# A change to a kernel

A Trainium2 kernel in raw Bass. Each change is traced through the code before it is run; then its result is given, and at the end why.

## The inputs

From the reference program:

~~~python
kernel_name = 'mk_vit_tower_d1_tok_img768_r4_afa6cb'
~~~

The reference program's inputs, by name, type and shape:

~~~text
x: float32 [8, 3, 128, 128]
L0_tok_ln_gamma: float32 [3840]
L0_tok_ln_beta: float32 [3840]
L0_tok_w: float32 [3840, 192]
L0_tok_b: float32 [192]
L0_attn_qkv_w: float32 [576, 192]
L0_attn_qkv_b: float32 [576]
L0_attn_out_w: float32 [192, 192]
L0_attn_out_b: float32 [192]
L0_ffn_router_w: float32 [8, 192]
L0_ffn_w1: float32 [8, 192, 768]
L0_ffn_b1: float32 [8, 768]
L0_ffn_w2: float32 [8, 768, 192]
L0_ffn_b2: float32 [8, 192]
~~~

## The kernel

This version passes the check below. Parts that the changes do not touch are left out, as marked.

~~~python
from contextlib import ExitStack
import concourse.bass as bass
from concourse import mybir
F32 = mybir.dt.float32
F32R = mybir.dt.float32r
U32 = mybir.dt.uint32
ALU = mybir.AluOpType
ACT = mybir.ActivationFunctionType
AX_X = mybir.AxisListType.X
P = 128
PATCH = 16
LN_EPS = 1e-5
# ... lines 13 to 15 left out
def vit_tower(nc, x, tok_gamma, tok_beta, tok_w, tok_b, qkv_w, qkv_b, out_w, out_b,
              router_w, w1, b1, w2, b2, out):
    B, C, IMG, _ = x.shape
    D = tok_w.shape[1]
    E, _, F = w1.shape
    GRID = IMG // PATCH
    S = GRID * GRID
    T = B * S
    TT = T // P
    HD = D // HEADS
    NK = S // STRIDE
    SHIFTS = 5
    FEAT = SHIFTS * C * PATCH * PATCH
    QR = PATCH // 2
    REM = D - P
# ... lines 31 to 41 left out
    with ExitStack() as ctx:
        def sb(name, shape, dt=F32):
            return ctx.enter_context(nc.sbuf_tensor(name, shape, dt))
        def sem(name):
            return ctx.enter_context(nc.semaphore(name))
# ... lines 47 to 79 left out
        merge = sb("merge", [P, (2 * C + 4) * D])
# ... lines 81 to 87 left out
        halo = sb("halo", [P, 4 * T])
        x_halo = halo[:, 0:2 * T].rearrange("p (k t) -> p k t", k=2)
        sq_halo = halo[:, 2 * T:].rearrange("p (k t) -> p k t", k=2)
        W1H, W1L, W1R, W2S = 0, F, 2 * F, 3 * F
        wsplit = [sb(f"wsplit{i}", [P, 3 * F + FC * 2 * D], F32R) for i in range(2)]
        wlmh = wsplit[1][:, 0:NX * LMH].rearrange("p (k n) -> p k n", k=NX)
        stage0 = sb("stage0", [P, STAGE])
        staged = [stage0[:, :], early[:, 0:STAGE]]
        mcol = sb("mcol", [P, 2, 2])
        u_bias = sb("u_bias", [P, 2, D])
        u_sum, bias_row = u_bias[:, 0], u_bias[:, 1]
        tokb_row = sb("tokb_row", [1, D])
        outb_row = sb("outb_row", [P, D])
        st4 = sb("st4", [P, 6, TT])
        h_raw = sb("h", [P, TT * D])
        h = h_raw[:, :].rearrange("p (t d) -> p t d", t=TT)
        pick = h_raw[:, 0:2 * HALO].rearrange("p (k n) -> p k n", k=2)
        t_a = sb("t_a", [P, TT, D])
        beta_part = t_a[:, 0]
        raw = sb("raw", [P, 9 * 2 * P])
        wraw = raw[0:WROWS, :].rearrange("p (n d) -> p n d", n=9)
        wat = sb("wat", [P, 3, SPAN], F32R)
        b1raw = sb("b1raw", [E * FC, P])
        b1t = sb("b1t", [P, E * FC])
        bqk = sb("bqk", [P, 4])
        bias_v = sb("bias_v", [P, 2])
        const_row = sb("const_row", [P, D])
        bn = sb("bn", [P, 2, TT, 6])
# ... lines 116 to 121 stand in the diff
                 for a in (stage0[:, 0:TT * 2 * P], stage0[:, TT * 2 * P:2 * TT * 2 * P], norm[:, :])]
        nt = sb("nt", [P, 4, T], F32R)
        G, TG = 2, 2 * P
        vv = shifted[:, 0:TT * 2 * D].rearrange("p (t s n) -> p t s n", t=TT, s=2)
        qk_prod = shifted[:, TT * 2 * D:TT * 2 * D + G * 4 * TG].rearrange("p (g s k t) -> p g s k t", g=G, s=2, k=2)
        vbd = shifted[:, TT * 5 * D:TT * 5 * D + B * D].rearrange("p (b n) -> p b n", b=B)
        part_sum = [a.rearrange("p (r t n) -> p r t n", r=2, t=2) for a in (halo[:, 4 * D:8 * D], raw[:, 8 * D:12 * D])]
        PROWS = HEADS * (NK + 2)
        ptsb = halo[0:PROWS, 3 * T:4 * T]
        qt = sq[:, 0, :, :]
        kbd_a = sq[:, 1, 1, :].rearrange("p (i g k) -> p i g k", i=G, g=8)
        near_t = sq[:, 1, 0, :].rearrange("p (g t) -> p g t", g=G)
        sq_part = sq[:, 2, 1, :]
        b2_rows = sq[:, 0:2].rearrange("p a b t -> p (a b t)")[:, 0:E * D]
        kbd_b = sq[:, 2, 0, 0:B * 4 * NK].rearrange("p (i g k) -> p i g k", i=G, g=4)
        NS = NK + 2
        sc = sb("sc", [P, TT, HEADS, NS])
        pr = sb("pr", [P, TT, HEADS, NS])
        mx = sb("mx", [P, TT, HEADS])
        den = sb("den", [P, TT, HEADS])
        rden = sb("rden", [P, TT, HEADS])
        ao = merge[:, 0:TT * 2 * P].rearrange("p (t n) -> p t n", t=TT)
        aot = big_r[:, 0:4 * T].rearrange("p (k t) -> p k t", k=4)
        h2 = merge[:, TT * 2 * P:TT * (2 * P + D)].rearrange("p (t n) -> p t n", t=TT)
        acc = h2
        n2t = big_r[:, 4 * T:8 * T].rearrange("p (k t) -> p k t", k=4)
        g_hi = big_r[:, 8 * T:12 * T].rearrange("p (k t) -> p k t", k=4)
        g_lo = big_r[:, 12 * T:16 * T].rearrange("p (k t) -> p k t", k=4)
        NG = 4
        gf = early[:, STAGE:STAGE + NG * T].rearrange("p (k t) -> p k t", k=NG)
        lg = sb("lg", [P, TT, E])
        top = sb("top", [P, TT, 8])
        topi = sb("topi", [P, TT, 8], U32)
        topf = sb("topf", [P, TT, 8])
        oh = sb("oh", [P, 2, TT, E])
        gs = sb("gs", [P, 4, TT])
        gates = sb("gates", [P, TT, E])
        lgt = halo[0:E, T:2 * T]
        d_gb, d_halo_w, d_tokb, d_rows, d_small, d_bqk, d_out = (
            sem(n) for n in ("d_gb", "d_halo_w", "d_tokb", "d_rows", "d_small", "d_bqk", "d_out"))
        d_img = [sem(f"d_img{c}") for c in range(C)]
        d_wsh = [[sem(f"d_wsh{half}_{s}") for s in range(SHIFTS)] for half in range(2)]
        d_stage = [sem("d_stage0"), sem("d_stage1")]
        s_first_cols = sem("s_first_cols")
        d_prev = [sem(f"d_prev{t}") for t in range(TT)]
        c_edge, c_pick, c_halo0, c_gath0, c_pool, c_band, c_shiftm, c_ones, c_mask, c_euler = (
            sem(n) for n in ("c_edge", "c_pick", "c_halo0", "c_gath0", "c_pool", "c_band", "c_shiftm", "c_ones",
                             "c_mask", "c_euler"))
        s_gbps, s_gb0, s_gb, s_picked, s_m, s_mw, s_gather = (
            sem(n) for n in ("s_gbps", "s_gb0", "s_gb", "s_picked", "s_m", "s_mw", "s_gather"))
        s_tile = [sem(f"s_tile{c}") for c in range(C)]
        s_xt, s_xhi, s_xlo, s_xsq = (sem(n) for n in ("s_xt", "s_xhi", "s_xlo", "s_xsq"))
        s_ht, s_hcopy, s_hedge, s_hhi, s_hlo, s_hsq = (
            sem(n) for n in ("s_ht", "s_hcopy", "s_hedge", "s_hhi", "s_hlo", "s_hsq"))
        s_merge, s_scaled, s_whi, s_wlo = (sem(n) for n in ("s_merge", "s_scaled", "s_whi", "s_wlo"))
        s_wdup, s_watps, s_wathi, s_watlo = (sem(n) for n in ("s_wdup", "s_watps", "s_wathi", "s_watlo"))
        s_beta, s_bias, s_emb, s_sumsq, s_meansq = (sem(n) for n in ("s_beta", "s_bias", "s_emb", "s_sumsq", "s_meansq"))
# ... lines 179 to 185 stand in the diff
        s_mask, s_maskx, s_prod, s_nearps, s_nearsb, s_sps, s_mx, s_sub, s_exp, s_rden = (
            sem(n) for n in ("s_mask", "s_maskx", "s_prod", "s_nearps", "s_nearsb", "s_sps", "s_mx", "s_sub", "s_exp", "s_rden"))
        s_ptps, s_pt, s_pv, s_nvp, s_nv, s_pvn, s_ao, s_aodup = (
            sem(n) for n in ("s_ptps", "s_pt", "s_pv", "s_nvp", "s_nv", "s_pvn", "s_ao", "s_aodup"))
        s_vbias, s_row, s_hrow, s_at, s_ahi, s_alo, s_op, s_h2 = (
            sem(n) for n in ("s_vbias", "s_row", "s_hrow", "s_at", "s_ahi", "s_alo", "s_op", "s_h2"))
        s_n2t, s_n2hi, s_n2lo = (sem(n) for n in ("s_n2t", "s_n2hi", "s_n2lo"))
        s_rl, s_rlsb, s_rt, s_gsub, s_gexp, s_gtop, s_gidx, s_gate = (
            sem(n) for n in ("s_rl", "s_rlsb", "s_rt", "s_gsub", "s_gexp", "s_gtop", "s_gidx", "s_gate"))
        d_b2, s_b2add = (sem(n) for n in ("d_b2", "s_b2add"))
        s_mm1, s_gelu, s_ghi, s_glo, s_mm2 = (sem(n) for n in ("s_mm1", "s_gelu", "s_ghi", "s_glo", "s_mm2"))
        s_w1hi, s_w2hi, s_w1m, s_w1lo, s_w2lo = (
            sem(n) for n in ("s_w1hi", "s_w2hi", "s_w1m", "s_w1lo", "s_w2lo"))
        s_evl, s_acc, s_dve = (sem(n) for n in ("s_evl", "s_acc", "s_dve"))
        block = ctx.enter_context(nc.Block())
        XB = [1, 2, 3, 4, 5, 6]
        HB = [1, 2, 3, 4]
        WB = [5, 0, 6, 5]
        EMB0, SQB, UB, BETAB = 1, 6, 0, 7
        NTB, QB, KB, VB, VRB, NB, SB = (6, 5), (2, 4), (1, 3), (6, 5), (1, 6, 3, 5), (2, 4), (0, 7)
        PTB, PVB, ATB, OB, N2B = (2, 4), (0, 7), (1, 6), (2, 4), (3, 5)
        RB, VBB, RTB = 7, 3, 6
        EARLY = 3
        IDLE = 2
        LAG = 3
        HPB = [0, 1, 2, 3]
        AB = [4, 5, 6, 7]
# ... lines 213 to 221 left out
        def pieces(first, last):
            cut = first + (last - first) // 16 * 16
            return [(first, cut)] + [(cut, last)] * (cut < last)
# ... lines 225 to 270 left out
        def small_dmas(sp):
            def every(ap):
                return ap.unsqueeze(0).broadcast_to([P, ap.shape[0]])
# ... lines 274 to 278 left out
            for n, (o, m) in enumerate(((0, P), (P, REM), (D, P), (D + P, REM))):
                sp.dma_start(bqk[0:m, n:n + 1], qkv_b[o:o + m].unsqueeze(1),
                             allow_slow_non_contiguous=True).then_inc(d_bqk, 16)
            for rows, n, o in ((slice(0, P), 0, 2 * D), (slice(0, REM), 1, 2 * D + P), (slice(REM, P), 1, 2 * D + P)):
                sp.dma_start(bias_v[rows, n:n + 1], qkv_b[o:o + rows.stop - rows.start].unsqueeze(1),
                             allow_slow_non_contiguous=True).then_inc(d_bqk, 16)
        SMALL_DMAS, BQK_DMAS = 4, 7
        def triple(dst, x_of, w_of, x_stationary, first=True, last=True):
            order = ((0, 0), (0, 1), (1, 0), (2, 2), (3, 2)) if x_stationary else \
                ((0, 0), (1, 0), (0, 1), (2, 2), (3, 2))
            for n, (a, b) in enumerate(order):
                lhs, rhs = (x_of(a), w_of(b)) if x_stationary else (w_of(b), x_of(a))
                mm = nc.tensor.matmul(dst, lhs, rhs, start=(first and n == 0), stop=(last and n == 4))
            return mm
        def high_products(dst, x_of, w_of, x_stationary=False, first=True):
            for n, (a, b) in enumerate(((0, 0), (0, 1), (2, 2))):
                lhs, rhs = (x_of(a), w_of(b)) if x_stationary else (w_of(b), x_of(a))
                nc.tensor.matmul(dst, lhs, rhs, start=(first and n == 0), stop=False)
# ... lines 297 to 313 left out
        def _(sp):
# ... lines 315 to 322 left out
            for half in range(2):
                for s in range(SHIFTS):
                    lo = half * P + OFF[s]
                    first, last = max(0, lo), min(2 * P, lo + P)
                    for a, z in pieces(first, last):
# ... lines 328 to 338 left out
            sp.dma_start(tokb_row[:], tok_b.unsqueeze(0)).then_inc(d_tokb, 16)
# ... lines 340 to 350 left out
            sp.dma_start(b2_rows, b2.rearrange("e d -> (e d)").unsqueeze(0).broadcast_to([P, E * D])).then_inc(d_b2, 16)
# ... lines 352 to 362 left out
        def _(pool):
# ... lines 364 to 380 left out
            for k in range(2):
                for first, count, base, per in ((0, QR, 0, PATCH), (C * QR, QR, 1 - PATCH, PATCH),
                                                 (64, PATCH, k * (PATCH - P), 1)):
                    to = pick[:, k, first:first + C * count].rearrange("p (c n) -> p c n", c=C)
                    nc.gpsimd.affine_select(out=to, in_=to, compare_op=ALU.not_equal, fill=1.0, base=base,
                                            pattern=[[0, C], [-per, count]], channel_multiplier=1).then_inc(c_pick, 1)
# ... lines 387 to 389 left out
            for to, first, across, count in ((sides, 0, [[0, 2], [C * QR, 2]], QR),
# ... lines 391 to 393 left out
                then(nc.gpsimd.affine_select(out=to, in_=to, compare_op=ALU.is_ge, fill=0.0, base=-first,
                                             pattern=[[-a, n] for a, n in across] + [[-count, C]],
                                             channel_multiplier=1))
                then(nc.gpsimd.affine_select(out=to, in_=to, compare_op=ALU.is_ge, fill=0.0, base=first + count - 1,
                                             pattern=across + [[count, C]], channel_multiplier=-1))
# ... lines 399 to 428 left out
                                         base=0, pattern=[[-8, 16]], channel_multiplier=1))
            then(nc.gpsimd.affine_select(out=group[:], in_=group[:], compare_op=ALU.is_ge, fill=0.0,
                                         base=7, pattern=[[8, 16]], channel_multiplier=-1))
            then(nc.gpsimd.tensor_tensor(group8[:], group[:, 0:8], group[:, 8:16], ALU.add))
            then(nc.gpsimd.memset(tri[:], 0.0))
            then(nc.gpsimd.affine_select(out=tri[:], in_=tri[:], compare_op=ALU.is_ge, fill=NEG,
                                         base=0, pattern=[[-1, NK], [1, 8]], channel_multiplier=0))
            then(nc.gpsimd.tensor_tensor(tri_p[:], tri[:],
                                         group8[:, :].unsqueeze(1).broadcast_to([P, NK, 8]), ALU.mult))
            then(nc.gpsimd.memset(near[:], 0.0))
            then(nc.gpsimd.affine_select(out=near[:], in_=near[:], compare_op=ALU.not_equal, fill=NEG,
                                         base=0, pattern=[[-1, 2], [-8, 16]], channel_multiplier=1))
            then(nc.gpsimd.affine_select(out=near[:, 1], in_=near[:, 1], compare_op=ALU.not_equal, fill=NEG,
                                         base=0, pattern=[[-S, 16]], channel_multiplier=1))
            for e in range(E):
                nc.gpsimd.memset(iota_e[:, e:e + 1], float(e)).then_inc(c_mask, 1)
            pool.wait_ge(s_wlo, 2 * C + 1)
            pool.wait_ge(s_beta, 1)
            nc.gpsimd.memset(vv[0:1, :, 1], 0.0).then_inc(s_first_cols, 1)
            nc.gpsimd.memset(qk_prod[:, :, 1, :, 0:1], 0.0).then_inc(s_first_cols, 1)
            def rstd(which, g):
                pool.wait_ge(s_ve, which * G + g + 1)
                nc.gpsimd.tensor_tensor(rs[:, which, 2 * g:2 * g + 2], ve[:, which, 2 * g:2 * g + 2],
                                        neg_half[:, 0:2], ALU.pow).then_inc(s_rs, 1)
            pool.wait_ge(c_ones, 3)
            for g in range(G):
                ts = slice(2 * g, 2 * g + 2)
# ... lines 456 to 467 stand in the diff
            def near_values(g):
                ts = slice(2 * g, 2 * g + 2)
                pool.wait_ge(s_exp, g + 1)
                for s in range(2):
                    nc.gpsimd.tensor_tensor(part_sum[g][:, s].rearrange("p t (g d) -> p t g d", d=HD),
                                            vv[:, ts, s].rearrange("p t (g d) -> p t g d", d=HD),
                                            pr[:, ts, :, NK + s].unsqueeze(3).broadcast_to([P, 2, HEADS, HD]),
                                            ALU.mult).then_inc(s_nvp, 1)
                pool.wait_ge(s_nvp, 2 * g + 2)
                nc.gpsimd.tensor_tensor(part_sum[g][:, 0], part_sum[g][:, 0], part_sum[g][:, 1],
                                        ALU.add).then_inc(s_nv, 1)
            for g in range(G):
                pool.wait_ge(s_vtok, 2 * g + 2)
                for t in (2 * g, 2 * g + 1):
                    pool.wait_ge(d_prev[t], 16 * len(pieces(1, P)))
                near_values(g)
            pool.wait_ge(s_nv, G)
            rstd(1, 0)
            rstd(1, 1)
            pool.wait_ge(s_n2lo, G)
            split_low_w1(pool, 1, 1)
            pool.wait_ge(c_euler, 1)
            pool.wait_ge(s_gsub, 1)
            nc.gpsimd.tensor_tensor(gs[:, 1], euler[:], gs[:, 0], ALU.pow).then_inc(s_gexp, 1)
            pool.wait_ge(s_glo, 2)
            split_low_w2(pool, 1, 1)
            with pool.Fori(1, E // 2) as i:
# ... lines 495 to 497 left out
        def _(act):
# ... lines 499 to 534 left out
            copy(wlmh[:, 0:2 * C, D:D + 2].rearrange("p (h c) k -> p h c k", h=2),
                 mcol[:, :, :].unsqueeze(2).broadcast_to([P, 2, C, 2])).then_inc(s_mw, 1)
# ... lines 537 to 539 left out
            for c in range(C):
                nc.scalar.activation(w_sum[:, 1, c], wsh[:, 0, 1, c * D:(c + 1) * D], ACT.Copy,
                                     scale=gb[:, 1, 0, c:c + 1]).then_inc(s_scaled, 1)
# ... lines 543 to 567 left out
            nc.scalar.activation(st4[:, 1], ps[:, BETAB, 400:400 + 2 * TT:2], ACT.Copy,
                                 scale=1.0 / FEAT).then_inc(s_meansq, 1)
            act.wait_ge(s_mask, 2)
            copy(mask_x[:], mask[:, :].unsqueeze(1).unsqueeze(1).broadcast_to([P, 2, HEADS, NS])).then_inc(s_maskx, 1)
            act.wait_ge(d_stage[0], 16 * STAGE_DMAS)
            split_high(0, 0)
            split_high(0, 1)
            small_high(3)
            copy(b1t[:], ps[:, WB[3], 400:400 + E * FC]).then_inc(s_wathi, 1)
            def high_parts(g, ps_ready, banks, dst, done):
                act.wait_ge(ps_ready, g + 1)
                copy(dst[:, 0:4:2, g * TG:(g + 1) * TG],
                     ps[:, banks[g], :].rearrange("p (k t) -> p k t", k=2)).then_inc(done, 1)
            def transposed_q(g):
                cols = slice(g * TG, (g + 1) * TG)
                act.wait_ge(s_qt, g + 1)
                nc.scalar.activation(qt[:, 0, cols], ps[:, QB[g], 0:TG], ACT.Identity,
                                     bias=bqk[:, 0:1]).then_inc(s_qtsb, 1)
                nc.scalar.activation(qt[0:REM, 1, cols], ps[0:REM, QB[g], TG:2 * TG], ACT.Identity,
                                     bias=bqk[0:REM, 1:2]).then_inc(s_qtsb, 1)
            def values(g):
                act.wait_ge(s_tok, 2 * g + 2)
                copy(vv[:, 2 * g:2 * g + 2, 0], ps[:, VB[g], 0:2 * D].rearrange("p (t n) -> p t n", t=2)).then_inc(s_vtok, 2)
            def near_rows(g):
                act.wait_ge(s_nearps, g + 1)
                copy(near_t[:, g], ps[:, NB[g], 0:TG]).then_inc(s_nearsb, 1)
            def exponentials(g):
                act.wait_ge(s_sub, g + 1)
                nc.scalar.activation(pr[:, 2 * g:2 * g + 2], sc[:, 2 * g:2 * g + 2], ACT.Exp,
                                     scale=float(HD) ** -0.5).then_inc(s_exp, 1)
            def transposed_p(g):
                act.wait_ge(s_ptps, g + 1)
# ... lines 600 to 608 stand in the diff
            act.wait_ge(d_bqk, 16 * BQK_DMAS)
            transposed_q(0)
            last_columns_again(0, 1, n1)
            high_parts(1, s_nt, NTB, nt, s_nhi)
            values(0)
            act.wait_ge(s_emb, G)
            act.wait_ge(d_stage[1], 16 * STAGE_DMAS)
            split_high(1, 0)
            split_high(1, 1)
            near_rows(0)
            transposed_q(1)
            exponentials(0)
            values(1)
            near_rows(1)
            transposed_p(0)
            split_high(1, 2)
            exponentials(1)
            split_high(1, 3)
            transposed_p(1)
            for g in range(G):
                act.wait_ge(s_ao, g + 1)
                copy(ao[:, 2 * g:2 * g + 2, D:], ao[:, 2 * g:2 * g + 2, P:D]).then_inc(s_aodup, 1)
                high_parts(g, s_at, ATB, aot, s_ahi)
            nc.scalar.activation(table_in[:], neg_half[:, 0:1], ACT.Gelu)
            for g in range(G):
                last_columns_again(1, g, n2)
                high_parts(g, s_n2t, N2B, n2t, s_n2hi)
            def pair(i, last, first=False):
                for j in range(2 * FC):
                    k, f, slot = i * (2 * FC) + j, j % FC, j // FC
                    act.wait_ge(s_mm1, k + 1)
                    nc.scalar.activation(gf[:, j % NG], ps[:, HPB[j % 4], :], ACT.Gelu,
                                         bias=b1t[:, bass.ds(k, 1)]).then_inc(s_gelu, 1)
                    act.wait_ge(s_gelu, k + 1)
                    copy(g_hi[:, j % NG], gf[:, j % NG]).then_inc(s_ghi, 1)
                    if last and slot == 1 or first and slot == 0:
# ... lines 645 to 649 left out
            pair(0, False, first=True)
# ... lines 651 to 654 left out
        def _(pe):
# ... lines 656 to 665 left out
            def warm(count):
                for _ in range(count):
# ... lines 668 to 775 left out
            for k in range(2):
                beta_product(gb_halo[0:HALO, k], w_halo[0:HALO, k])
            pe.wait_ge(d_tokb, 16)
            beta_product(band[0:1, BAND0 - 1:BAND0 + 1], tokb_row[:]).then_inc(s_beta, 1)
            pe.wait_ge(s_hhi, 1)
            pe.wait_ge(s_hlo, 1)
            pe.wait_ge(s_mw, 2)
            chunk(2 * C, (0, 1))
            chunk(2 * C + 1, (0, 1))
            pe.wait_ge(s_first, 1)
            pe.wait_ge(s_betapart, 1)
            for k in range(2):
                nc.tensor.matmul(ps[:, BETAB, k * D:(k + 1) * D], first_rows[:, k:k + 1].broadcast_to([P, P]), beta_part,
                                 start=True, stop=True)
            for t in range(TT):
                mm = nc.tensor.matmul(ps[:, BETAB, 400 + 2 * t:402 + 2 * t], sq_part[:, t * P:(t + 1) * P],
                                      first_rows[:, 0:1].broadcast_to([P, 2]), start=True, stop=True)
            mm.then_inc(s_beta, 1)
            chunk(2 * C - 1, (0, 1))
            chunk(2 * C, (2, 3))
            chunk(2 * C + 1, (2, 3))
            chunk(2 * C - 1, (2, 3))
            pe.wait_ge(s_watlo, 1)
            small_transposes(3)
            def transposes(g, src, ready, count, banks, done, again=None):
                for r in range(2):
                    for n in range(2):
                        t = 2 * g + n
# ... lines 804 to 810 stand in the diff
            def nx(cols):
                return lambda a: nt[:, a, cols]
            def wx_(cols):
                return lambda b: wat[:, b, cols]
            def transposed_q(g):
                cols = slice(g * TG, (g + 1) * TG)
                triple(ps[:, QB[g], 0:TG], nx(cols), wx_(slice(0, P)), False)
                triple(ps[0:REM, QB[g], TG:2 * TG], nx(cols), wx_(slice(P, D)), False).then_inc(s_qt, 1)
            def transposed_k(g):
                cols = slice(g * TG, (g + 1) * TG)
                triple(ps[:, KB[g], 0:TG], nx(cols), wx_(slice(D, D + P)), False)
                triple(ps[0:REM, KB[g], TG:2 * TG], nx(cols), wx_(slice(D + P, 2 * D)), False).then_inc(s_kt, 1)
            def values(t):
                own = slice(t * P, (t + 1) * P)
                triple(ps[:, VB[t // 2], t % 2 * D:(t % 2 + 1) * D], nx(own), wx_(slice(2 * D, 3 * D)), True).then_inc(s_tok, 1)
            def repeated_v(t):
                pe.wait_ge(s_vtok, t // 2 * 2 + 2)
                pe.wait_ge(s_prod, t // 2 * 4 + 4)
                for n in range(2):
                    mm = nc.tensor.matmul(ps[0:PROWS, VRB[t], n * D:(n + 1) * D],
                                          sel[:, n].rearrange("p g s -> p (g s)"), vv[:, t, 0], start=True, stop=True)
                mm.then_inc(s_vps, 1)
            def masks(g):
                pe.wait_ge(s_maskx, 1)
                nc.tensor.matmul(ps[:, SB[g], 0:2 * HEADS * NS], ident, mask_x[:, :].rearrange("p t g s -> p (t g s)"),
                                 start=True, stop=False)
            def scores_of(g):
                return ps[:, SB[g], 0:2 * HEADS * NS].rearrange("p (t g s) -> p t g s", t=2, s=NS)
# ... lines 839 to 862 left out
            def keep_busy(count, bank=N2B[1]):
                for _ in range(count):
                    nc.tensor.matmul(ps[:, bank, :], wat[:, 0, 0:P], wat[:, 0, 0:512], start=True, stop=True)
            def transposed_p(g):
                pe.wait_ge(s_exp, g + 1)
                for n in range(2):
                    mm = nc.tensor.transpose(ps[0:PROWS, PTB[g], n * P:(n + 1) * P],
                                             pr[:, 2 * g + n].rearrange("p g s -> p (g s)"), ident)
                mm.then_inc(s_ptps, 1)
            def strided_values(g):
                pe.wait_ge(s_vbd, 2 * g + 2)
                pe.wait_ge(s_pt, g + 1)
                for b in range(4 * g, 4 * g + 4):
                    n = b // 2 % 2
                    mm = nc.tensor.matmul(ps[b % 2 * S:(b % 2 + 1) * S, PVB[g], n * D:(n + 1) * D],
                                          ptsb[:, b * S:(b + 1) * S], vbd[0:PROWS, b], start=True, stop=True)
                mm.then_inc(s_pv, 1)
            def projection(g):
                own = [slice((2 * g + n) * P, (2 * g + n + 1) * P) for n in range(2)]
                w = wx_(slice(OUT0, OUT0 + D))
                pe.wait_ge(s_ahi, g + 1)
                high_products(ps[:, OB[g], 0:D], lambda a: aot[:, a, own[0]], w, True)
                pe.wait_ge(s_alo, g + 1)
                low_products(ps[:, OB[g], 0:D], lambda a: aot[:, a, own[0]], w, True)
                triple(ps[:, OB[g], D:2 * D], lambda a: aot[:, a, own[1]], w, True).then_inc(s_op, 1)
            pe.wait_ge(s_meansq, 1)
            pe.wait_ge(s_watlo, 2)
            pe.wait_ge(s_bias, 1)
            pe.wait_ge(s_watlo, 3)
            masks(0)
# ... lines 893 to 899 stand in the diff
            high_products(ps[:, QB[0], 0:TG], nx(first_half), wx_(slice(0, P)))
            high_products(ps[:, KB[0], 0:TG], nx(first_half), wx_(slice(D, D + P)))
            pe.wait_ge(s_nlo, 1)
            low_products(ps[:, QB[0], 0:TG], nx(first_half), wx_(slice(0, P)))
            triple(ps[0:REM, QB[0], TG:2 * TG], nx(first_half), wx_(slice(P, D)), False).then_inc(s_qt, 1)
            low_products(ps[:, KB[0], 0:TG], nx(first_half), wx_(slice(D, D + P)))
            triple(ps[0:REM, KB[0], TG:2 * TG], nx(first_half), wx_(slice(D + P, 2 * D)), False).then_inc(s_kt, 1)
            pe.wait_ge(s_t2, TT)
            pe.wait_ge(s_watlo, 4)
            pe.wait_ge(s_wathi, 5)
            pe.wait_ge(d_bqk, 16 * BQK_DMAS)
            for n, (col, part) in enumerate(((0, 0), (0, 1), (1, 2))):
                mm = nc.tensor.matmul(ps[:, VBB, 0:D], bias_v[:, col:col + 1].broadcast_to([P, P]),
# ... lines 913 to 919 stand in the diff
            pe.wait_ge(s_nhi, 2)
            pe.wait_ge(s_nlo, 2)
            transposed_q(1)
            near_scores(0)
            pe.wait_ge(s_row, 1)
            transposed_k(1)
            values(2)
            values(3)
            strided_scores(1)
            near_by_heads(1)
            repeated_v(0)
            repeated_v(1)
            transposed_p(0)
            near_scores(1)
            strided_values(0)
# ... lines 935 to 945 stand in the diff
            def layer1(i, j):
                ws = wsplit[j // FC]
                c0 = (j % FC) * P
                if j % FC == 0:
                    pe.wait_ge(s_w1m, i * 2 + j // FC + 1)
                    pe.wait_ge(s_w1lo, i * 2 + j // FC + 1)
                triple(ps[:, HPB[j % 4], :], lambda a: n2t[:, a, :],
                       lambda b: ws[:, offs[b] + c0:offs[b] + c0 + P], False).then_inc(s_mm1, 1)
            def layer2(i, j):
                f, slot = j % FC, j // FC
                w2c = wsplit[slot][:, W2S + f * 2 * D:W2S + (f + 1) * 2 * D]
                if f == 0:
                    pe.wait_ge(s_w2lo, i * 2 + slot + 1)
                pe.wait_ge(s_glo, i * (2 * FC) + j + 1)
                for t in range(TT):
                    tok = slice(t * P, (t + 1) * P)
                    if f == 0:
                        pe.wait_ge(s_acc, (i * 2 + slot) * TT + t + 1)
                    nc.tensor.matmul(ps[:, AB[t], 0:2 * D], g_hi[:, j % NG, tok], w2c,
                                     start=(f == 0), stop=False)
                    nc.tensor.matmul(ps[:, AB[t], D:2 * D], g_lo[:, j % NG, tok], w2c[:, D:],
# ... lines 967 to 973 stand in the diff
                router = ps[0:E, RB, cols], lambda a: n2t[:, a, cols], wx_(slice(ROUT0, ROUT0 + E))
                chunk0 = ps[:, HPB[0], cols], router[1], lambda b: wsplit[0][:, offs[b]:offs[b] + P]
                high_products(*router)
                high_products(*chunk0)
                pe.wait_ge(s_n2lo, g + 1)
                low_products(*router).then_inc(s_rl, 1)
                mm = low_products(*chunk0)
                if g == 1:
# ... lines 982 to 988 stand in the diff
                        mm.then_inc(s_mm1, 1)
            pe.wait_ge(s_rlsb, 1)
            for t in range(TT):
                mm = nc.tensor.transpose(ps[:, RTB, t * E:(t + 1) * E], lgt[:, t * P:(t + 1) * P], ident[0:E, 0:E])
            mm.then_inc(s_rt, 1)
            def last_layer2(fs):
                i = E // 2 - 1
                for t in range(TT):
                    tok = slice(t * P, (t + 1) * P)
                    for f in fs:
                        j = FC + f
                        w2c = wsplit[1][:, W2S + f * 2 * D:W2S + (f + 1) * 2 * D]
                        if t == 0:
                            pe.wait_ge(s_glo, i * (2 * FC) + j + 1)
                        if f == 0:
                            pe.wait_ge(s_acc, (E - 1) * TT + t + 1)
                        dst = ps[:, AB[t], 0:D]
                        nc.tensor.matmul(dst, g_hi[:, j % NG, tok], w2c[:, 0:D], start=(f == 0), stop=False)
                        nc.tensor.matmul(dst, g_hi[:, j % NG, tok], w2c[:, D:], start=False, stop=False)
                        nc.tensor.matmul(dst, g_lo[:, j % NG, tok], w2c[:, D:], start=False,
                                         stop=(f == FC - 1)).then_inc(s_mm2, 1)
            def steps(i, last):
                for j in range(2 * FC):
                    if j % FC == FC - 1 and not (last and j >= FC):
                        layer2(i, j)
                    if j + LAG < 2 * FC:
                        layer1(i, j + LAG)
# ... lines 1016 to 1030 left out
        def _(dve):
# ... lines 1032 to 1073 left out
            def merge(half, c, s):
# ... lines 1075 to 1078 left out
                if s == 0:
                    nc.vector.tensor_scalar(dst, src, gam, None, ALU.mult).then_inc(s_merge, 1)
                else:
# ... lines 1082 to 1085 left out
                    nc.vector.scalar_tensor_tensor(out=dst, in0=src, scalar=gam, in1=dst,
                                                   op0=ALU.mult, op1=ALU.add).then_inc(s_merge, 1)
            def merge_halo(k):
                nc.vector.tensor_scalar(wm_halo[0:HALO, k], w_halo[0:HALO, k], gb_halo[0:HALO, k, 0:1],
                                        None, ALU.mult).then_inc(s_merge, 1)
# ... lines 1091 to 1107 left out
            tt(picked[0:HALO], ps[0:HALO, UB, 0:60].rearrange("p (k j n) -> p k j n", k=2, j=2),
               column[0:HALO].unsqueeze(2).broadcast_to([HALO, 2, 2, SHIFTS * C]), ALU.mult).then_inc(s_picked, 1)
# ... lines 1110 to 1146 left out
            def patch_statistics(g):
                ts = slice(2 * g, 2 * g + 2)
                dve.wait_ge(s_emb, g + 1)
                link(nc.vector.tensor_scalar(st4[:, 0, ts].unsqueeze(2), ps[:, EMB0 + 2 * g:EMB0 + 2 * g + 2, D:D + 1],
                                             -1.0 / FEAT, None, ALU.mult))
                dve.wait_ge(s_meansq, 1)
                link(tt(st4[:, 2, ts], st4[:, 0, ts], st4[:, 0, ts], ALU.mult))
                link(tt(st4[:, 3, ts], st4[:, 1, ts], st4[:, 2, ts], ALU.subtract))
                nc.vector.tensor_scalar(st4[:, 4, ts], st4[:, 3, ts], LN_EPS, None, ALU.add).then_inc(s_stat, 1)
            def less_mean(g):
                for t in (2 * g, 2 * g + 1):
                    nc.vector.scalar_tensor_tensor(out=t_a[:, t], in0=u_sum, scalar=st4[:, 0, t:t + 1],
                                                   in1=ps[:, EMB0 + t, HIGH0:LMH], op0=ALU.mult,
# ... lines 1160 to 1164 left out
            def embedding(g):
                dve.wait_ge(s_pow, g + 1)
                for t in (2 * g, 2 * g + 1):
                    dve.wait_ge(s_t2, t + 1)
                    nc.vector.scalar_tensor_tensor(out=h[:, t], in0=t_a[:, t], scalar=st4[:, 5, t:t + 1],
                                                   in1=bias_row, op0=ALU.mult, op1=ALU.add).then_inc(s_h, 1)
            def statistics(which, g, src, ready, count):
                for t in (2 * g, 2 * g + 1):
                    dve.wait_ge(ready, count(t))
                    nc.vector.bn_stats(bn[:, which, t], src[:, t]).then_inc(s_bn, 1)
                for t in (2 * g, 2 * g + 1):
                    dve.wait_ge(s_bn, which * TT + t + 1)
                    nc.vector.bn_aggr(mv[:, which, t], bn[:, which, t]).then_inc(s_mv, 1)
                dve.wait_ge(s_mv, which * TT + 2 * g + 2)
                nc.vector.tensor_scalar(ve[:, which, 2 * g:2 * g + 2].unsqueeze(2), mv[:, which, 2 * g:2 * g + 2, 1:2],
                                        LN_EPS, None, ALU.add).then_inc(s_ve, 1)
            def normalised(which, g, src, dst):
                dve.wait_ge(s_rs, which * G + g + 1)
                for t in (2 * g, 2 * g + 1):
                    nc.vector.tensor_scalar(dst[:, t, 0:D], src[:, t], mv[:, which, t, 0:1],
                                            rs[:, which, t:t + 1], ALU.subtract, ALU.mult).then_inc(s_n, 1)
            def low_parts(g, hi_ready, banks, dst, done):
                dve.wait_ge(hi_ready, g + 1)
                cols = slice(g * TG, (g + 1) * TG)
                tt(dst[:, 1:4:2, cols], ps[:, banks[g], :].rearrange("p (k t) -> p k t", k=2),
                   dst[:, 0:4:2, cols].bitcast(F32), ALU.subtract).then_inc(done, 1)
            def key_blocks(g):
                dve.wait_ge(d_bqk, 16 * BQK_DMAS)
                dve.wait_ge(s_kt, g + 1)
                for kbd, m, n, gs_ in ((kbd_a, P, 0, 8), (kbd_b, REM, 1, 4)):
                    keys = ps[0:m, KB[g], n * TG:(n + 1) * TG:STRIDE]
                    nc.vector.scalar_tensor_tensor(
                        out=kbd[0:m, g], in0=keys.unsqueeze(1).broadcast_to([m, gs_, 4 * NK]),
                        scalar=bqk[0:m, 2 + n:3 + n],
                        in1=head_of_row[0:m, 0:gs_].unsqueeze(2).broadcast_to([m, gs_, 4 * NK]),
                        op0=ALU.add, op1=ALU.mult).then_inc(s_kbd, 1)
            patch_statistics(0)
            dve.wait_ge(s_bias, 1)
            less_mean(0)
            with_low_weights(0)
# ... lines 1205 to 1211 stand in the diff
            with_low_weights(1)
            embedding(1)
            statistics(0, 1, h, s_h, lambda t: t + 1)
            normalised(0, 1, h, n1)
            key_blocks(0)
            def near_products(g):
                dve.wait_ge(s_first_cols, 2)
                dve.wait_ge(s_qtsb, 2 * g + 2)
                for n, m in enumerate((P, REM)):
                    for s in range(2):
                        nc.vector.scalar_tensor_tensor(
                            out=qk_prod[0:m, g, s, n, s:TG], in0=ps[0:m, KB[g], n * TG:(n + 1) * TG - s],
                            scalar=bqk[0:m, 2 + n:3 + n], in1=qt[0:m, n, g * TG + s:(g + 1) * TG],
                            op0=ALU.add, op1=ALU.mult).then_inc(s_prod, 1)
            def v_blocks(n):
                dve.wait_ge(s_vps, n + 1)
                tt(vbd[0:PROWS, 2 * n:2 * n + 2].rearrange("p b (g d) -> p b g d", d=HD),
                   ps[0:PROWS, VRB[n], 0:2 * D].rearrange("p (b g d) -> p b g d", b=2, d=HD),
                   head_of_key[0:PROWS, :].unsqueeze(1).unsqueeze(3).broadcast_to([PROWS, 2, HEADS, HD]),
                   ALU.mult).then_inc(s_vbd, 1)
            def scores(g):
                ts = slice(2 * g, 2 * g + 2)
                dve.wait_ge(s_sps, g + 1)
                from_pe = ps[:, SB[g], 0:2 * HEADS * NS].rearrange("p (t g s) -> p t g s", t=2, s=NS)
                nc.vector.tensor_reduce(mx[:, ts], from_pe, AX_X, ALU.max).then_inc(s_mx, 1)
                dve.wait_ge(s_mx, g + 1)
                tt(sc[:, ts], from_pe, mx[:, ts].unsqueeze(3).broadcast_to([P, 2, HEADS, NS]),
# ... lines 1239 to 1244 left out
            def outputs(g):
# ... lines 1246 to 1253 left out
                tt(ao[:, ts, 0:D].rearrange("p t (g d) -> p t g d", d=HD),
                   acc_g[:, 1].rearrange("p t (g d) -> p t g d", d=HD),
                   rden[:, ts].unsqueeze(3).broadcast_to([P, 2, HEADS, HD]), ALU.mult).then_inc(s_ao, 1)
            near_products(0)
            low_parts(1, s_nhi, NTB, nt, s_nlo)
# ... lines 1259 to 1272 left out
            low_parts(0, s_ahi, ATB, aot, s_alo)
# ... lines 1274 to 1282 left out
            low_parts(1, s_ahi, ATB, aot, s_alo)
            normalised(1, 0, h2, n2)
            residual(1)
            low_parts(0, s_n2hi, N2B, n2t, s_n2lo)
            normalised(1, 1, h2, n2)
            low_parts(1, s_n2hi, N2B, n2t, s_n2lo)
# ... lines 1289 to 1297 left out
            def their_experts():
# ... lines 1299 to 1302 left out
                iota3 = iota_e[:, :].unsqueeze(1).broadcast_to([P, TT, E])
                for n in range(2):
                    link(tt(oh[:, n], iota3, topf[:, :, n:n + 1].broadcast_to([P, TT, E]), ALU.is_equal))
            def gate_values():
# ... lines 1307 to 1309 left out
                link(tt(gs[:, 3], gs[:, 1], gs[:, 2], ALU.mult))
                for n in range(2):
                    link(tt(oh[:, n], oh[:, n], gs[:, 2 + n].unsqueeze(2).broadcast_to([P, TT, E]), ALU.mult))
                tt(gates[:], oh[:, 0], oh[:, 1], ALU.add).then_inc(s_gate, 1)
                dve.wait_ge(s_gate, 1)
            def add_bias(e, t):
# ... lines 1316 to 1318 left out
                nc.vector.scalar_tensor_tensor(out=acc[:, t], in0=b2_rows[:, bass.ds(e * D, D)],
                                               scalar=gates[:, t, bass.ds(e, 1)], in1=acc[:, t],
                                               op0=ALU.mult, op1=ALU.add).then_inc(s_b2add, 1)
# ... lines 1322 to 1324 left out
            def add_last_expert():
                e = E - 1
                for t in range(TT):
                    dve.wait_ge(s_b2add, e * TT + t + 1)
                    dve.wait_ge(s_mm2, e * (FC * TT) + (FC - 2) * TT + 2 * t + 2)
                    nc.vector.scalar_tensor_tensor(out=acc[:, t], in0=ps[:, AB[t], 0:D],
                                                   scalar=gates[:, t, e:e + 1], in1=acc[:, t],
                                                   op0=ALU.mult, op1=ALU.add).then_inc(s_acc, 1)
            def add_expert(e):
                for t0 in range(0, TT, 2):
                    for t in (t0, t0 + 1):
                        dve.wait_ge(s_b2add, e * TT + t + 1)
                        dve.wait_ge(s_mm2, e * (FC * TT) + (FC - 1) * TT + t + 1)
                        nc.vector.scalar_tensor_tensor(out=t_a[:, t], in0=ps[:, AB[t], 0:D],
                                                       scalar=gates[:, t, bass.ds(e, 1)], in1=acc[:, t],
                                                       op0=ALU.mult, op1=ALU.add).then_inc(s_evl, 1)
                    for t in (t0, t0 + 1):
                        dve.wait_ge(s_evl, e * TT + t + 1)
                        nc.vector.scalar_tensor_tensor(out=acc[:, t], in0=ps[:, AB[t], D:2 * D],
                                                       scalar=gates[:, t, bass.ds(e, 1)], in1=t_a[:, t],
                                                       op0=ALU.mult, op1=ALU.add).then_inc(s_acc, 1)
            def pair(i, last, first=False):
                for slot in range(2):
                    for j in range(LAG, FC + LAG):
# ... lines 1349 to 1355 left out
                        if first and slot == 0 and j == LAG:
# ... lines 1357 to 1367 left out
            pair(0, False, first=True)
# ... lines 1369 to 1390 left out
~~~

## The check

Each version is built for the chip and then run in the instruction-level simulator with its race detector on. The run must end, and the outputs must be finite and agree with the reference within bounds. A version can fail by a data race, a semaphore race, a deadlock, NaN or inf, wrong values, a read of memory that it has not written, or a refusal by the build. The simulator fills memory that was never written with NaN and refuses most reads of bytes that still belong to an earlier tile. The race detector takes semaphore waits and drains, with what follows from them, as order. Queue order serves between TensorE's matmuls and transposes, except in the row-tile case below; on another engine it does not order a compute instruction's write after an earlier compute instruction's read, whatever the distance. It also counts as data races, when nothing orders them, two engines on one PSUM bank and 32-partition quadrant, reads included; two matmuls from different row tiles of one tiling mode into one bank and quadrant; and two Pool instructions in which different Q7 cores both read or both write the same 16 partitions, the cores being counted from each operand's start partition. A wait on an engine's compute instruction covers its earlier compute instructions. Most reads of SBUF or PSUM bytes last written under another tensor's name are refused, padding included.

## Change 1, to the kernel above

~~~diff
--- before.py
+++ after.py
@@ -116,6 +116,8 @@
         mv = sb("mv", [P, 2, TT, 2])
         ve = sb("ve", [P, 2, TT])
         rs = sb("rs", [P, 2, TT])
+        minus_mean = sb("minus_mean", [P, 2])
+        shift0 = sb("shift0", [P, 2])
         norm = sb("norm", [P, TT * 2 * P])
         n1 = n2 = norm[:, :].rearrange("p (t n) -> p t n", t=TT)
         tiles = [a.rearrange("p (w q x) -> p w q x", w=GRID, q=QR)
@@ -179,7 +181,8 @@
         s_first, s_betapart, s_sqpart = (sem(n) for n in ("s_first", "s_betapart", "s_sqpart"))
         s_stat, s_pow = (sem(n) for n in ("s_stat", "s_pow"))
         s_t1, s_t2, s_h = (sem(n) for n in ("s_t1", "s_t2", "s_h"))
-        s_bn, s_mv, s_ve, s_rs, s_n, s_ndup = (sem(n) for n in ("s_bn", "s_mv", "s_ve", "s_rs", "s_n", "s_ndup"))
+        s_bn, s_mv, s_ve, s_rs, s_n, s_ndup, s_shift = (
+            sem(n) for n in ("s_bn", "s_mv", "s_ve", "s_rs", "s_n", "s_ndup", "s_shift"))
         s_nt, s_nhi, s_nlo = (sem(n) for n in ("s_nt", "s_nhi", "s_nlo"))
         s_qt, s_qtsb, s_kt, s_kbd = (sem(n) for n in ("s_qt", "s_qtsb", "s_kt", "s_kbd"))
         s_vps, s_vbd, s_tok, s_vtok = (sem(n) for n in ("s_vps", "s_vbd", "s_tok", "s_vtok"))
@@ -456,12 +459,19 @@
                 pool.wait_ge(s_stat, g + 1)
                 nc.gpsimd.tensor_tensor(st4[:, 5, ts], st4[:, 4, ts], neg_half[:, ts], ALU.pow).then_inc(s_pow, 1)
                 if g == 0:
+                    pool.wait_ge(s_mv, 2)
+                    nc.gpsimd.tensor_scalar(minus_mean[:].unsqueeze(2), mv[:, 0, 0:2, 0:1], -1.0, None,
+                                            ALU.mult).then_inc(s_shift, 1)
                     rstd(0, 0)
+                    pool.wait_ge(s_rs, 1)
+                    pool.wait_ge(s_shift, 1)
+                    nc.gpsimd.tensor_tensor(shift0[:], minus_mean[:], rs[:, 0, 0:2], ALU.mult).then_inc(s_shift, 1)
             rstd(0, 1)
             pool.wait_ge(s_nlo, G)
             split_low_w1(pool, 0, 0)
             split_low_w2(pool, 0, 0)
-            pool.wait_ge(s_n, TT)
+            pool.wait_ge(s_n, 2)
+            pool.wait_ge(s_ndup, 4)
             pool.wait_ge(s_row, 1)
             nc.gpsimd.tensor_tensor(h[:, :, :], h[:, :, :], const_row[:, :].unsqueeze(1).broadcast_to([P, TT, D]),
                                     ALU.add).then_inc(s_hrow, 1)
@@ -600,9 +610,14 @@
                 copy(ptsb[:, g * TG:(g + 1) * TG], ps[0:PROWS, PTB[g], 0:TG]).then_inc(s_pt, 1)
             def last_columns_again(which, g, dst):
                 for t in (2 * g, 2 * g + 1):
-                    act.wait_ge(s_n, which * TT + t + 1)
+                    act.wait_ge(s_n, which * TT + t - 1)
                     copy(dst[:, t, D:], dst[:, t, P:D]).then_inc(s_ndup, 1)
-            last_columns_again(0, 0, n1)
+            act.wait_ge(s_rs, 1)
+            act.wait_ge(s_shift, 2)
+            for first in (0, P):
+                for t in range(2):
+                    nc.scalar.activation(n1[:, t, D if first else 0:] if first else n1[:, t, 0:D], h[:, t, first:D], ACT.Identity,
+                                         bias=shift0[:, t:t + 1], scale=rs[:, 0, t:t + 1]).then_inc(s_ndup, 1)
             high_parts(0, s_nt, NTB, nt, s_nhi)
             split_high(0, 2)
             split_high(0, 3)
@@ -804,7 +819,7 @@
                         if r == 0:
                             pe.wait_ge(ready, count(t))
                         elif again:
-                            pe.wait_ge(again, count(t))
+                            pe.wait_ge(s_ndup, again(t))
                         mm = nc.tensor.transpose(ps[:, banks[g], r * TG + n * P:r * TG + (n + 1) * P],
                                                  src[:, t, r * P:(r + 1) * P], ident)
                 mm.then_inc(done, 1)
@@ -893,7 +908,7 @@
             masks(1)
             for _ in range(IDLE):
                 nc.tensor.matmul(ps[:, NTB[0], :], xh[:, 0, 0:P], xh[:, 0, :], start=True, stop=True)
-            transposes(0, n1, s_n, lambda t: t + 1, NTB, s_nt, s_ndup)
+            transposes(0, n1, s_ndup, lambda t: t + 1, NTB, s_nt, lambda t: t + 3)
             pe.wait_ge(s_t2, 2)
             first_half = slice(0, TG)
             pe.wait_ge(s_nhi, 1)
@@ -913,7 +928,7 @@
                                       wat[:, part, OUT0:OUT0 + D].bitcast(F32), start=(n == 0), stop=(n == 2))
             mm.then_inc(s_vbias, 1)
             values(0)
-            transposes(1, n1, s_n, lambda t: t + 1, NTB, s_nt, s_ndup)
+            transposes(1, n1, s_n, lambda t: t - 1, NTB, s_nt, lambda t: t + 3)
             values(1)
             strided_scores(0)
             near_by_heads(0)
@@ -935,11 +950,11 @@
             repeated_v(2)
             repeated_v(3)
             transposed_p(1)
-            transposes(0, ao, s_ao, lambda t: t // 2 + 1, ATB, s_at, s_aodup)
+            transposes(0, ao, s_ao, lambda t: t // 2 + 1, ATB, s_at, lambda t: t // 2 + 1)
             strided_values(1)
             projection(0)
             pe.wait_ge(s_vbd, TT)
-            transposes(1, ao, s_ao, lambda t: t // 2 + 1, ATB, s_at, s_aodup)
+            transposes(1, ao, s_ao, lambda t: t // 2 + 1, ATB, s_at, lambda t: t // 2 + 1)
             keep_busy(3)
             projection(1)
             offs = (W1H, W1L, W1R)
@@ -967,7 +982,7 @@
                                      start=False, stop=(f == FC - 1)).then_inc(s_mm2, 1)
             pe.wait_ge(s_w1m, 1)
             pe.wait_ge(s_w1lo, 1)
-            transposes(0, n2, s_n, lambda t: TT + t + 1, N2B, s_n2t, s_ndup)
+            transposes(0, n2, s_n, lambda t: TT + t - 1, N2B, s_n2t, lambda t: TT + t + 3)
             for g in range(G):
                 cols = slice(g * TG, (g + 1) * TG)
                 pe.wait_ge(s_n2hi, g + 1)
@@ -982,7 +997,7 @@
                     mm.then_inc(s_mm1, 1)
                 for j in range(1, EARLY):
                     if (g, j) == (0, 1):
-                        transposes(1, n2, s_n, lambda t: TT + t + 1, N2B, s_n2t, s_ndup)
+                        transposes(1, n2, s_n, lambda t: TT + t - 1, N2B, s_n2t, lambda t: TT + t + 3)
                     mm = triple(ps[:, HPB[j], cols], lambda a: n2t[:, a, cols],
                                 lambda b: wsplit[0][:, offs[b] + j * P:offs[b] + (j + 1) * P], False)
                     if g == 1:
@@ -1205,7 +1220,6 @@
             embedding(0)
             statistics(0, 0, h, s_h, lambda t: t + 1)
             patch_statistics(1)
-            normalised(0, 0, h, n1)
             small_low_parts((3,))
             less_mean(1)
             low_parts(0, s_nhi, NTB, nt, s_nlo)
~~~

### Trace

1. Hunks in the diff's order.
- Hunk 1: new SBUF tensors `minus_mean` [P,2] and `shift0` [P,2], 8 bytes per partition of data each.
- Hunk 2: new semaphore `s_shift`.
- Hunk 3: Pool computes `minus_mean` from `mv`, then `shift0` from `minus_mean` and `rs`. The wait before Pool's update of `h` changes from `s_n` TT to `s_n` 2 plus `s_ndup` 4.
- Hunk 4: ACT's `last_columns_again` waits `which * TT + t - 1`. The call for (0, 0) becomes four activations writing `n1[:, 0:2]`, each adding 1 to `s_ndup`.
- Hunk 5: inside PE's `transposes`, `pe.wait_ge(again, count(t))` becomes `pe.wait_ge(s_ndup, again(t))`.
- Hunks 6, 7, 9, 10: the n1 and n2 callers get new counts and a lambda for `again`.
- Hunk 8: both `ao` callers pass `lambda t: t // 2 + 1` in place of `s_aodup`.
- Hunk 11: DVE drops `normalised(0, 0, h, n1)`.

2. New operands. `minus_mean[:].unsqueeze(2)` is [P,2,1] and so is `mv[:, 0, 0:2, 0:1]`. Both are SBUF, which Pool may access. `shift0[:]`, `minus_mean[:]` and `rs[:, 0, 0:2]` are all [P,2]. The activations take [P,1] columns as bias and scale, which the Trainium skill's ScalarE page allows as per-partition pointer operands. For first = 0, the output is `n1[:, t, 0:D]` and the input `h[:, t, 0:D]`. For first = P, the output is `n1[:, t, D:]`, 2P - D columns, and the input `h[:, t, P:D]`, D - P columns. The replaced copy `dst[:, t, D:]` from `dst[:, t, P:D]` had the same pair of widths, so they match. The value h·rstd + (-mean·rstd) equals (h - mean)·rstd up to rounding.

3. Could Pool deadlock on `s_mv`? At g = 0 Pool first issues the pow with `s_pow`. DVE's `embedding(0)` needs `s_pow` 1, and `statistics(0, 0, ...)` then raises `s_mv` to 2 and `s_ve` to 1. None of this needs a later Pool instruction. Pool then runs `rstd(0, 0)`, waits `s_rs` 1 and `s_shift` 1, and brings `s_shift` to 2. DVE next runs `patch_statistics(1)`, giving `s_stat` 2 for Pool's g = 1. No cycle is visible.

4. Are ACT's reads of `h` and scalars ordered? `statistics` waits `s_h` t+1 before each `bn_stats`, and `s_bn` and `s_mv` before the `ve` write. Pool waits `s_ve` 1 before `rs`, and ACT waits `s_rs` 1 and `s_shift` 2. That covers `h[:, 0:2]`, `rs[:, 0, 0:2]` and `shift0`. Pool's own read-after-write pairs are covered by its waits on `s_shift` 1 and `s_rs` 1.

5. Is ACT's write of `norm` safe against older users? `norm` also backs the third image tile. The chain into `s_rs` passes DVE's `s_emb` wait in `patch_statistics(0)`, a PE completion following the embedding products for that group. The exact lines consuming the tile are left out. The replaced DVE write depended on the same `s_rs` chain, and the extra `s_shift` only strengthens it.

6. Does Pool's update of `h` come after all readers? `h` tiles 0 and 1 are now read by the four ACT activations, so `s_ndup` 4 covers them. Tiles 2 and 3 are read by DVE's `normalised(0, 1, ...)`, whose two increments are the first two of `s_n`. `s_n` 2 covers them, and the earlier `bn_stats` too. This closes.

7. Counts for n1. ACT order is (first 0, t 0), (first 0, t 1), (first P, t 0), (first P, t 1), so `s_ndup` reads 1, 2, 3, 4. PE group 0 waits r = 0 at 1 and 2, r = 1 at 3 and 4: exact. Group 1: `s_n` becomes 1 at t = 2 and 2 at t = 3; ACT waits `t - 1` = 1, 2 and so does PE. `s_ndup` becomes 5 and 6, and `t + 3` gives 5 and 6. All agree.

8. Counts for n2. `s_n` stands at 2 and goes to 3, 4, 5, 6. `TT + t - 1` gives 3, 4, 5, 6 on both PE and ACT. `s_ndup` goes to 7, 8, 9, 10, and `TT + t + 3` gives 7, 8, 9, 10. Correct for every t.

9. Does the removed DVE block take an ordering with it? It held a wait on `s_rs` 1. DVE's later `low_parts(0, s_nhi, ...)` waits on ACT, which waits on PE's `s_nt`, which follows `s_ndup` 4. The later DVE write of `n2` over these bytes is behind that chain. No gap is found.

10. The `ao` calls. What does r = 1 wait for now? The caller is `transposes(0, ao, s_ao, lambda t: t // 2 + 1, ATB, s_at, lambda t: t // 2 + 1)`. With r = 0, t = 0 and 1 wait `s_ao` 1. With r = 1 the line is `pe.wait_ge(s_ndup, again(t))`, which is `s_ndup` ≥ 1. `s_ndup` passed 4 long before, since PE itself waited for 4 in `transposes(0, n1, ...)`. So this wait holds nothing back.

11. What does r = 1 read, and who writes it? It reads `src[:, t, P:2 * P]`, thus `ao[:, t, P:D]` and `ao[:, t, D:]`. The first part is DVE's, covered by `s_ao`. The second is written by ACT: `copy(ao[:, 2 * g:2 * g + 2, D:], ao[:, 2 * g:2 * g + 2, P:D]).then_inc(s_aodup, 1)`, itself issued after `act.wait_ge(s_ao, g + 1)`. ACT and PE are thus released by the same `s_ao` increment, and the only link between copy and transpose was `s_aodup`. Does another wait in PE supply it? In group 0 the waits just before are those of `transposed_p(1)`, `s_exp` 2, which comes from ACT before the copy is issued. `s_ahi` comes after the copy, but PE waits for it only in `projection(0)`, after the transposes. ACT's `high_parts(g, s_at, ...)` follows the transposes.

12. Group 1: r = 1 at t = 2 and 3 waits `s_ndup` ≥ 2, also stale. `projection(0)` waits `s_ahi` 1, which covers only the group 0 copy. ACT's group 1 copy stays unordered with the transposes in the same way. As the ScalarE copy and TensorE read SBUF on independent queues, the accesses to `ao[:, t, D:]` are a write and a read with no order.

13. Could this surface first as an unwritten or foreign read? `ao` is a view of the `merge` tensor, whose bytes were used by earlier merge work under the same name. Which of them are in `ao[:, t, D:]` is in left-out lines. Stale values would also spoil the result, but the missing order exists on every schedule. No deadlock arises, since the weakened wait is always satisfied.

14. Weighing. The n1 and n2 renumbering, the Pool arithmetic and the `h` guard all close. The `ao` transposes lost their wait on `s_aodup` because `transposes` now names `s_ndup` for every caller. The forecast is a data race on `ao[:, 0:2, D:]`, between ACT's duplicate copy and PE's r = 1 transpose, met first in group 0 and again in group 1.

Verdict before the run: it fails with a data race (chance of passing: 3 in 100).

### Result

The version failed with a data race.

~~~text
RaceCondition: Single-core race (core 0)
READ(merge) without proper synchronization with prior op WRITE(merge) which is Activation instruction #78, but this READ is only synchronized with Activation instructions through #75.
Prior Instruction I-551 : ACT Activation wait:S[s_ao]>=1 out=[dt.float32@merge_set+192:[[1920, 128], [256, 2], [1, 64]]] in=[dt.float32@merge_set+128:[[1920, 128], [256, 2], [1, 64]], 0, 1, 0] func=ActivationFunctionType.Copy  update:S[s_aodup]++1
Current Instruction I-1240 :  PE Matmult wait:S[s_ndup]>=1 out=[dt.float32@ps_set+768:[[4096, 128], [1, 128]]] in=[dt.float32@band_set+160:[[432, 128], [1, 128]], dt.float32@merge_set+128:[[1920, 128], [1, 128]]] start_tensor_calc=True stop_tensor_calc=True is_transpose=True tile_size=(128, 128) tile_position=(0, 0) 
~~~

## Trying a fix

Steps 10 and 11 found it: I-551 is the ACT copy into `ao[:, 0:2, D:]` (merge+192, `s_aodup`), and I-1240 is PE's transpose of merge+128, waiting on the stale `S[s_ndup]>=1`. Both `ao` callers need `s_aodup` back, while the n1 and n2 callers keep `s_ndup`.

~~~diff
--- before.py
+++ after.py
@@ -813,5 +813,5 @@
             pe.wait_ge(s_watlo, 1)
             small_transposes(3)
-            def transposes(g, src, ready, count, banks, done, again=None):
+            def transposes(g, src, ready, count, banks, done, again=None, dup=s_ndup):
                 for r in range(2):
                     for n in range(2):
@@ -820,5 +820,5 @@
                             pe.wait_ge(ready, count(t))
                         elif again:
-                            pe.wait_ge(s_ndup, again(t))
+                            pe.wait_ge(dup, again(t))
                         mm = nc.tensor.transpose(ps[:, banks[g], r * TG + n * P:r * TG + (n + 1) * P],
                                                  src[:, t, r * P:(r + 1) * P], ident)
@@ -951,9 +951,9 @@
             repeated_v(3)
             transposed_p(1)
-            transposes(0, ao, s_ao, lambda t: t // 2 + 1, ATB, s_at, lambda t: t // 2 + 1)
+            transposes(0, ao, s_ao, lambda t: t // 2 + 1, ATB, s_at, lambda t: t // 2 + 1, s_aodup)
             strided_values(1)
             projection(0)
             pe.wait_ge(s_vbd, TT)
-            transposes(1, ao, s_ao, lambda t: t // 2 + 1, ATB, s_at, lambda t: t // 2 + 1)
+            transposes(1, ao, s_ao, lambda t: t // 2 + 1, ATB, s_at, lambda t: t // 2 + 1, s_aodup)
             keep_busy(3)
             projection(1)
~~~

ACT raises `s_aodup` once per group, so the counts 1 and 2 from `t // 2 + 1` match and each copy precedes its r = 1 transposes. The copies wait on `s_ao` and PE on `s_aodup` at the same places as before the change, so no new cycle arises. The n1 and n2 waits stay as traced. What remains is a fault the race hid, in the new ACT writes of `n1` or in left-out users of `s_n` or `s_ndup`; that seems unlikely. Chance of passing: 92 in 100.

The patched version passed the check.

The pass shows that waits on `s_aodup` at 1 and 2 cure the race. That the group 1 caller needs its wait too follows from the code, since no run tested it alone; the patched version was not run on a chip. The patch cures the race with no order beyond what stood before change 1, and keeps the new `n1` path whole. It gives up no overlap that was safe. No other printed caller needs mending: those of n1 and n2 take the default `dup=s_ndup`.

## Why change 1 failed

The rule is in the message: a READ needs synchronization with the prior WRITE of its bytes. The Trainium skill's architecture page likewise calls unsynchronized access to one memory by independent engines a real hazard. Before the change, the parameter `again` carried `s_aodup` itself, so `pe.wait_ge(again, count(t))` waited for the copy. A chip could transpose stale columns (not run).

The trace in hindsight. The forecast was right in its cause and in the race first met, but step 14 names `ao[:, 0:2, D:]` for both groups; in group 1 the copy writes `ao[:, 2:4, D:]`. Steps 10 and 11 decided it: `s_ndup` had already passed the counts asked of it, and only `s_aodup` tied the copy to the r = 1 read. The n1 counts (1 to 4, then 5 and 6) and n2 counts (3 to 6 and 7 to 10) agree with the code, and the patched version passes with them unchanged, so the run supports steps 3 to 9 without showing each count. Step 5 rested partly on left-out lines about the image tile, and step 13 on left-out uses of `merge`. The group 1 race of step 12 is not named by the message; the patched version restores `s_aodup` there too.

To carry over. When a helper's semaphore parameter becomes a fixed name inside the helper, list every caller and check that the wait on the fixed semaphore, at that caller's count, or another wait before the read, is ordered after the write of that caller's bytes. A count that was passed before the write was issued orders nothing.
